# A change to a kernel

A Trainium2 kernel in raw Bass. Each change is traced through the code before it is run; then its result is given, and at the end why.

## The inputs

The reference program's inputs, by name, type and shape:

~~~text
x: float32 [12500, 256]
src: int32 [212500]
dst: int32 [212500]
L0_gnn_W_gcn: float32 [256, 64]
L0_gnn_b_gcn: float32 [64]
L0_gnn_g0: float32 [64]
L0_gnn_beta0: float32 [64]
L0_gnn_W1: float32 [64, 256]
L0_gnn_a_src1: float32 [4, 64]
L0_gnn_a_dst1: float32 [4, 64]
L0_gnn_b1: float32 [256]
L0_gnn_g1: float32 [256]
L0_gnn_beta1: float32 [256]
L0_gnn_W2: float32 [256, 256]
L0_gnn_a_src2: float32 [4, 64]
L0_gnn_a_dst2: float32 [4, 64]
L0_gnn_b2: float32 [256]
L0_gnn_g2: float32 [256]
L0_gnn_beta2: float32 [256]
L0_ffn_gamma: float32 [256]
L0_ffn_beta: float32 [256]
L0_ffn_Wr: float32 [256, 8]
L0_ffn_br: float32 [8]
L0_ffn_W1: float32 [8, 256, 512]
L0_ffn_b1: float32 [8, 512]
L0_ffn_W2: float32 [8, 512, 256]
L0_ffn_b2: float32 [8, 256]
~~~

## The kernel

This version passes the check below. Parts that the changes do not touch are left out, as marked.

~~~python
from contextlib import ExitStack
import concourse.bass as bass
from concourse import mybir
P = 128
F32 = mybir.dt.float32
BF16 = mybir.dt.bfloat16
I32 = mybir.dt.int32
U32 = mybir.dt.uint32
ALU = mybir.AluOpType
ACT = mybir.ActivationFunctionType
AX = mybir.AxisListType.X
MAX = bass.bass_isa.ReduceOp.max
HEADS, HID = 4, 64
FEAT = HEADS * HID
# ... lines 15 to 24 left out
    def __init__(self, eng, sem, start=0):
        self.eng, self.sem, self.start, self.n = eng, sem, start, 0
# ... lines 27 to 30 left out
def pace(eng, n, steps, ring=2):
    leads = [lead for _, lead in steps]
    low, high = -max(leads), n - min(leads)
    first = -(-(ring + max(0, -min(leads))) // ring)
    last = (n - max(leads)) // ring
    def turn(i, c, known):
        for fn, lead in steps:
            if not known or 0 <= ring * i + c + lead < n:
                fn(i, c + lead)
    first, last = (first, last) if last - first >= 2 else (n, n)
# ... lines 41 to 49 left out
    taken = []
    def __init__(self, nc, ctx, stage=""):
        self.nc, self.ctx, self.stage = nc, ctx, stage
    def sb(self, name, shape, dt=F32):
        return self.ctx.enter_context(self.nc.sbuf_tensor(self.stage + name, shape, dt))
    def ps(self, name, shape=(P, 512), dt=F32):
        return self.ctx.enter_context(self.nc.psum_tensor(self.stage + name, list(shape), dt))
    def sem(self, name):
        handle = self.nc.alloc_semaphore(name=name)
        Mem.taken.append(handle)
        return handle
# ... lines 61 to 64 left out
        Mem.taken = []
class Shapes:
    def __init__(self, n, e, experts, hidden):
        self.N, self.E = n, e
        self.NW = -(-n // P)
        self.TAIL = n - (self.NW - 1) * P
# ... lines 71 to 75 left out
        self.WB = next(b for b in (14, 7, 4, 2) if self.NW % b == 0)
        self.NB = self.NW // self.WB
        self.EX, self.HD = experts, hidden
# ... lines 79 to 82 left out
def wait(eng, sem, count):
    if not isinstance(count, int) or count > 0:
        eng.wait_ge(sem, count)
# ... lines 86 to 89 left out
    link(dve.scalar_tensor_tensor(out=var, in0=var, scalar=0.25, in1=var, op0=ALU.mult, op1=ALU.mult))
    link(dve.scalar_tensor_tensor(out=var, in0=st[:, :, 2], scalar=1.0 / FEAT, in1=var, op0=ALU.mult,
                                  op1=ALU.add))
    link(dve.scalar_tensor_tensor(out=var, in0=st[:, :, 5], scalar=1.0 / FEAT, in1=var, op0=ALU.mult,
                                  op1=ALU.add))
def one(n):
    return bass.ds(n, 1)
def at1(t, n):
    return t[:, bass.ds(n, 1), :].squeeze(1)
def build_constants(nc, M, K):
    ident = M.sb("ident", [P, P])
    ones = M.sb("ones", [P, P])
    zeros = M.sb("zeros", [P, WIDE])
    count_i = M.sb("count_i", [P, P], I32)
    count = M.sb("count", [P, P])
# ... lines 105 to 107 left out
    K.update(ident=ident, ones=ones, zeros=zeros, count=count, part=part, eps=eps)
    filled, counted = M.sem("const_filled"), M.sem("const_counted")
    with nc.Block() as block:
        @block.gpsimd
        def _(pool):
            pool.memset(ident[:, :], 0.0).then_inc(filled, 1)
            pool.wait_ge(filled, 1)
            pool.affine_select(out=ident[:, :], in_=ident[:, :], compare_op=ALU.not_equal, fill=1.0, base=0,
                               pattern=[[-1, P]], channel_multiplier=1)
            pool.iota(count_i[:, :], pattern=[[1, P]], base=0, channel_multiplier=0)
            pool.iota(part_i[:, :], pattern=[[1, 1]], base=0, channel_multiplier=1).then_inc(counted, 1)
        @block.vector
        def _(dve):
            dve.memset(ones[:, :], 1.0)
            dve.memset(zeros[:, :], 0.0)
            dve.memset(eps[:, :], EPS)
            dve.wait_ge(counted, 1)
            dve.tensor_copy(count[:, :], count_i[:, :])
            dve.tensor_copy(part[:, :], part_i[:, :])
def build_edge_tables(nc, M, K, S, src, dst, mod_rows):
    N, E, NG, NT, GT, LAST = S.N, S.E, S.NG, S.NT, S.GT, S.LAST
# ... lines 129 to 136 left out
    K.update(src_t=src_t, mod_t=mod_t, win_t=win_t, first_w=first_w, in_first=in_first, in_next=in_next,
             spread_ok=spread_ok, lead_w=lw)
    loaded_d, loaded_s, filled = M.sem("edge_dst_loaded"), M.sem("edge_src_loaded"), M.sem("edge_filled")
    step, rows_ready, padded = M.sem("edge_step"), M.sem("edge_rows_ready"), M.sem("edge_padded")
    stored, turned, taken = M.sem("edge_mod_stored"), M.sem("edge_turned"), M.sem("edge_taken")
    spread_max, spread_in = M.sem("edge_spread_max"), M.sem("edge_spread_in")
    with ExitStack() as scope:
        T = Mem(nc, scope)
# ... lines 145 to 191 left out
            def _(pool):
                pool.memset(raw_s[:, NT - 1, :], 0).then_inc(filled, 1)
                pool.wait_ge(spread_in, 1)
                pool.partition_all_reduce(widest[:, :], wide[:, :], GT, MAX).then_inc(spread_max, 1)
# ... lines 196 to 267 left out
def build_any_degrees(nc, M, K, S):
    NG, NW = S.NG, S.NW
    ok = K["spread_ok"]
    built, used, done, step = M.sem("deg_built"), M.sem("deg_used"), M.sem("deg_done"), M.sem("deg_step")
    Q = 4 * CH
    with ExitStack() as scope:
        T = Mem(nc, scope)
# ... lines 275 to 279 left out
        zb = T.sb("deg_zero", [P, P], BF16)
# ... lines 281 to 288 left out
                    dve.tensor_copy(cb[:, :], K["count"][:, :])
# ... lines 290 to 323 left out
def build_gcn_input(nc, M, K, S, x, W_gcn, mod_rows):
    N, NW, NWP, TAIL, WB, NB, NG = S.N, S.NW, S.NWP, S.TAIL, S.WB, S.NB, S.NG
    EIGHT = 8
    NO = NG // EIGHT
    feat = K["feat"]
    cleared, w_in, step = M.sem("gi_cleared"), M.sem("gi_weights"), M.sem("gi_step")
    x_in = [M.sem(f"gi_x{b}") for b in range(NB)]
    mods_in = [M.sem(f"gi_mods{b}") for b in range(2)]
    counted = M.sem("gi_counted")
    rooted, scaled = M.sem("gi_rooted"), M.sem("gi_scaled")
    staged, turned, copied = M.sem("gi_staged"), M.sem("gi_turned"), M.sem("gi_copied")
    product, placed = M.sem("gi_product"), M.sem("gi_placed")
    with ExitStack() as scope:
        T = Mem(nc, scope)
        wg = T.sb("w_gcn", [P, 2, HID])
        st = T.sb("gi_st", [P, NW, 6])
        mean, var = T.sb("gi_mean", [P, NW]), T.sb("gi_var", [P, NW])
        std = T.sb("gi_std", [P, NW])
        rstd = T.sb("gi_rstd", [P, NW])
# ... lines 343 to 349 left out
        def _(block):
            @block.sync
            def _(sp):
                sp.wait_ge(cleared, 1)
                for b in range(NB):
                    w0, w1 = b * WB, min((b + 1) * WB, NW - 1)
                    sp.dma_start(feat[:, w0:w1, 0:FEAT],
                                 x[w0 * P:w1 * P, :].rearrange("(w p) f -> p w f", p=P)).then_inc(x_in[b], 16)
                sp.dma_start(feat[0:TAIL, NW - 1, 0:FEAT], x[(NW - 1) * P:N, :]).then_inc(x_in[NB - 1], 16)
                sp.dma_start(wg[:, :, :], W_gcn.rearrange("(k p) f -> p k f", p=P)).then_inc(w_in, 16)
                def spread(i, c):
                    o = 2 * i + c
                    wait(sp, counted, EIGHT * (o - 1))
                    rows = mod_rows[bass.ds(o * EIGHT, EIGHT), :].rearrange("(a g) e -> a (g e)", a=1)
                    sp.dma_start(mods[:, c % 2, :, :].rearrange("p g e -> p (g e)"),
                                 rows.to_broadcast([P, EIGHT * GE])).then_inc(mods_in[c % 2], 16)
                pace(sp, NO, [(spread, 0)])
            @block.vector
            def _(dve):
                dve.memset(feat[:, NW - 1:NWP, :], 0.0).then_inc(cleared, 1)
# ... lines 370 to 378 stand in the diff
                def puts(i, c):
                    for slot in range(2):
                        w = 4 * i + 2 * c + slot
                        wait(dve, turned, w - 1)
                        dve.tensor_scalar(stage[:, slot, :], feat[:, bass.ds(w, 1), 0:FEAT].squeeze(1),
                                          mean[:, one(w)], rstd[:, bass.ds(w, 1)],
                                          ALU.subtract, ALU.mult).then_inc(staged, 1)
                def takes(i, c):
                    for slot in range(2):
                        w = 4 * i + 2 * c + slot
                        dve.wait_ge(product, w + 1)
                        dve.wait_ge(staged, w + 1)
# ... lines 391 to 409 left out
            def _(act):
                act.wait_ge(step, 6)
                act.activation(std[:, :], var[:, :], ACT.Sqrt, bias=K["eps"][:, 0:1]).then_inc(rooted, 1)
                def copy(i, c):
                    w, slot = 2 * i + c, c % 2
                    act.wait_ge(turned, w + 1)
                    wait(act, product, w - 1)
                    act.copy(xt[:, slot, :], ps_t[slot][:, 0:FEAT]).then_inc(copied, 1)
                pace(act, NW, [(copy, 0)])
            @block.tensor
            def _(pe):
                pe.wait_ge(w_in, 16)
                linear(pe, K, S, (2, P), stage, ps_t, xt, ps_o, wg, HID, staged, turned, copied, product, placed)
def build_fast_degrees(nc, M, K, S):
    NG, NW, NT, GT = S.NG, S.NW, S.NT, S.GT
    ok, tally = K["spread_ok"], K["tally"]
    names = "masked window_known turned taken done".split()
    masked, windows, turned, taken, done = [M.sem("fd_" + n) for n in names]
    with ExitStack() as scope:
        T = Mem(nc, scope, "fd_")
        share = T.sb("share", [P, 2, NG])
        at = T.sb("at", [GT, NT, 2, NW])
        next_w = T.sb("next_w", [GT, NT])
        rows = T.sb("rows", [GT, NT, 2, P])
# ... lines 434 to 472 left out
def build_gcn_table(nc, M, K, S, table):
    NW, WB, NB = S.NW, S.WB, S.NB
    feat = K["feat"]
    dinv = K["dinv"]
    step, rooted, placed, stored = [M.sem("gt_" + n) for n in "step rooted placed stored".split()]
    with nc.Block() as block:
        @block.vector
        def _(dve):
            link = Chain(dve, step)
            link(dve.tensor_scalar(K["deg"][:, :], K["deg"][:, :], 1.0, 1.0, ALU.add, ALU.max))
            dve.wait_ge(rooted, 1)
            link(dve.reciprocal(dinv[:, :], K["deg"][:, :]))
            for b in range(NB):
                v = feat[:, b * WB:(b + 1) * WB, 0:HID]
                dve.tensor_tensor(v, v, dinv[:, b * WB:(b + 1) * WB].unsqueeze(2).to_broadcast([P, WB, HID]),
                                  ALU.mult).then_inc(placed, 1)
        @block.scalar
        def _(act):
            act.wait_ge(step, 1)
            act.activation(K["deg"][:, :], K["deg"][:, :], ACT.Sqrt).then_inc(rooted, 1)
        @block.sync
        def _(sp):
            for b in range(NB):
                sp.wait_ge(placed, b + 1)
                rows = table[b * WB * P:(b + 1) * WB * P, :].rearrange("(w p) f -> p w f", p=P)
                sp.dma_start(rows, feat[:, b * WB:(b + 1) * WB, 0:HID]).then_inc(stored, 16)
            sp.wait_ge(stored, 16 * NB)
def linear(pe, K, S, parts, stage, ps_t, xt, ps_o, weights, width, staged, turned, copied, product, placed):
    def turn(i, c):
        w, slot = 2 * i + c, c % 2
# ... lines 503 to 508 left out
        w, slot = 2 * i + c, c % 2
# ... lines 510 to 516 left out
def edge_buffers(T, width, gat):
    B = dict(idx=T.sb("idx", [P, RING, CH], I32), rows=T.sb("rows", [P, RING, CH, width]),
             hot=T.sb("hot", [P, RING, CH, P]), ps_sum=[T.ps(f"ps_sum{i}") for i in range(2)])
# ... lines 520 to 525 left out
def fast_edges(L, M, K, S, B, table, mod_rows, width, gat):
    NG = S.NG
    feat = K["feat"]
    idx_staged, begun = M.sem(L + "idx_staged"), M.sem(L + "begun")
# ... lines 530 to 534 left out
        logit_step, weighed, msg_made = M.sem(L + "logit_step"), M.sem(L + "weighed"), M.sem(L + "msg_made")
# ... lines 536 to 622 left out
            dve.tensor_tensor(B["hot"][:, j, :, :], K["count"][:, :].unsqueeze(1).to_broadcast([P, CH, P]),
                              at1(K["mod_t"], g).unsqueeze(2).to_broadcast([P, CH, P]),
                              ALU.is_equal).then_inc(hot_built, 1)
# ... lines 626 to 633 left out
            link(dve.tensor_tensor(logit, B["rows"][:, j, :, FEAT:ROW], near[:, :, 0:HEADS], ALU.add))
# ... lines 635 to 643 left out
        steps = [(messages, 1), (add, -1), (logits, 2), (hots, 3)] if gat else [(add, 0), (hots, 3)]
# ... lines 645 to 653 left out
def any_edges(L, M, K, S, B, G, table, width, gat, maxima=False):
    NG, NW = S.NG, S.NW
    feat = K["feat"]
    names = ("step", "rows_in", "spread", "looked", "weighed", "summed", "window", "begun")
    step, rows_in, spread, looked, weighed, summed, window, begun = [M.sem(L + "any_" + n) for n in names]
# ... lines 659 to 708 left out
        count = K["count"][:, :].unsqueeze(1).to_broadcast([P, CH, P])
# ... lines 710 to 723 left out
            link(dve.tensor_tensor(B["hot"][:, 0, :, :], count, relc, ALU.is_equal))
# ... lines 725 to 732 left out
                link(dve.tensor_tensor(logit, B["rows"][:, 0, :, FEAT:ROW], near[:, :, 0:HEADS], ALU.add))
# ... lines 734 to 767 left out
        T = Mem(nc, scope, L)
# ... lines 769 to 781 left out
            def _(pool):
                either(pool, fast["gather"], slow["gather"])
            @block.scalar
            def _(act):
                either(act, fast["act"], slow["act"] if gat else None)
            @block.tensor
            def _(pe):
                either(pe, fast["pe"], slow["pe"])
            @block.vector
            def _(dve):
                either(dve, fast["dve"], slow["dve"])
            if gat:
                @block.sync
                def _(sp):
                    either(sp, fast["send_mods"], None)
def build_attention(nc, L, M, K, S, table):
    NW, NWP, NG = S.NW, S.NWP, S.NG
    feat = K["feat"]
    step, ranged, all_max, selfed = M.sem(L + "att_step"), M.sem(L + "att_ranged"), M.sem(L + "att_max"), M.sem(L + "att_self")
# ... lines 801 to 805 left out
        T = Mem(nc, scope, L + "att_")
# ... lines 807 to 814 left out
            def _(pool):
                pool.wait_ge(ranged, 1)
                pool.partition_all_reduce(all_[:, :], own[:, :], P, MAX).then_inc(all_max, 1)
# ... lines 818 to 832 left out
        T = Mem(nc, scope, L + "att_")
# ... lines 834 to 836 left out
        begun = M.sem(L + "att_begun")
        with nc.Block() as block:
            @block.gpsimd
            def _(pool):
                when(pool, flag, False, own_max["gather"])
            @block.tensor
            def _(pe):
                when(pe, flag, False, own_max["pe"])
            @block.vector
            def _(dve):
                def program(dve):
                    dve.tensor_copy(shift[:, 0:NW, :], feat[:, 0:NW, FEAT:ROW]).then_inc(begun, 1)
                    dve.wait_ge(begun, 1)
                    own_max["dve"](dve)
                when(dve, flag, False, program)
    with ExitStack() as scope:
        T = Mem(nc, scope, L + "att_")
# ... lines 854 to 859 left out
            def _(act):
                act.wait_ge(step, 9)
                act.activation(own_w[:, :, :], own_l[:, :, :], ACT.Exp).then_inc(selfed, 1)
# ... lines 863 to 885 left out
def build_batch_norm(nc, L, M, K, S, F, bias, gamma, beta, gat):
    N, NW, WB, NB, TAIL = S.N, S.NW, S.WB, S.NB, S.TAIL
    feat = K["feat"]
    params, rec_made, step = M.sem(L + "bn_params"), M.sem(L + "bn_rec"), M.sem(L + "bn_step")
    shaped, meaned, centred = M.sem(L + "bn_shaped"), M.sem(L + "bn_meaned"), M.sem(L + "bn_centred")
    squared, used, varied, rooted = (M.sem(L + "bn_squared"), M.sem(L + "bn_used"), M.sem(L + "bn_varied"),
                                     M.sem(L + "bn_rooted"))
    scale, offset = K["bn_scale"], K["bn_offset"]
    with ExitStack() as scope:
        T = Mem(nc, scope, L)
        bias_b = T.sb("bias_b", [P, F])
        mean = T.sb("mean", [P, F])
# ... lines 898 to 918 left out
            def _(sp):
                for to, x in ((bias_b, bias), (scale, gamma), (offset, beta)):
                    sp.dma_start(to[:, 0:F], x.rearrange("(a f) -> a f", a=1).to_broadcast([P, F])
                                 ).then_inc(params, 16)
# ... lines 923 to 956 left out
            def _(act):
                def squares(i, c):
                    b = 2 * i + c
                    act.wait_ge(centred, b + 1)
                    wait(act, used, b - 1)
                    act.activation(square[:, c % 2, :, :], batch(b), ACT.Square).then_inc(squared, 1)
                pace(act, NB, [(squares, 0)])
                act.wait_ge(varied, 1)
                act.activation(std[:, :], ps_v[:, 0:F], ACT.Sqrt, scale=1.0 / N, bias=K["eps"][:, 0:1]
                               ).then_inc(rooted, 1)
# ... lines 967 to 983 left out
def build_gat_input(nc, L, M, K, S, F, elu, W, a_src, a_dst, table):
    NW, WB, NB = S.NW, S.WB, S.NB
    feat, scale, offset = K["feat"], K["bn_scale"], K["bn_offset"]
# ... lines 987 to 991 left out
     product, placed, stored) = [M.sem(f"{L}gat_{n}") for n in sems]
    with ExitStack() as scope:
        T = Mem(nc, scope, L)
# ... lines 995 to 1024 left out
            def _(pool):
                pool.memset(heads[:, :, :], 0.0).then_inc(cleared, 1)
                def scaling(i, c):
                    n, slot = 2 * i + c, c % 2
                    wait(pool, shifted, n - 1)
                    pool.tensor_tensor(scl[:, slot, :], feat[:, one(n), 0:F].squeeze(1), scale[:, 0:F],
                                       ALU.mult).then_inc(scaled, 1)
                pace(pool, NW, [(scaling, 0)])
# ... lines 1033 to 1066 left out
                def expo(i, c):
                    n, slot = 2 * i + c, c % 2
                    act.wait_ge(clipped, n + 1)
                    wait(act, staged, n - 1)
                    act.activation(ex[:, slot, :], clp[:, slot, :], ACT.Exp).then_inc(exped, 1)
# ... lines 1072 to 1100 left out
def build_gnn(nc, M, K, S, x, src, dst, W_gcn, gcn, gats):
    mod_rows = nc.dram_tensor("mod_rows", (S.NG, GE), BF16).ap()
# ... lines 1103 to 1105 left out
    K["feat"] = M.sb("feat", [P, S.NWP, WIDE])
    with ExitStack() as scope:
        T = Mem(nc, scope)
# ... lines 1109 to 1124 left out
        for n, (W, a_src, a_dst, bias, gamma, beta) in enumerate(gats):
            L = f"gat{n}_"
            table = nc.dram_tensor(L + "table", (S.NW * P, ROW), F32).ap()
            build_gat_input(nc, L, T, K, S, W.shape[0], n > 0, W, a_src, a_dst, table)
            flag = build_attention(nc, L, T, K, S, table)
            build_edges(nc, L, T, K, S, table, mod_rows, ROW, True, flag)
            build_batch_norm(nc, L, T, K, S, FEAT, bias, gamma, beta, gat=True)
# ... lines 1132 to 1146 stand in the diff
        std2, rstd2 = T.sb("std2", [P, WB]), T.sb("rstd2", [P, WB])
# ... lines 1148 to 1164 stand in the diff
                for to, v in ((gm, gamma), (bt, beta), (brb, br)):
                    sp.dma_start(to[:, :], v.rearrange("(a f) -> a f", a=1).to_broadcast(
# ... lines 1167 to 1197 stand in the diff
                link = Chain(dve, step)
                def add_offset(b):
                    dve.wait_ge(scaled, b + 1)
                    dve.tensor_tensor(body(b), body(b), every(offset), ALU.add).then_inc(offset_in, 1)
# ... lines 1202 to 1217 stand in the diff
                    link(dve.tensor_tensor(var[:, :], var[:, :], rstd[:, :], ALU.mult))
                    dve.sem_inc(varied, 1)
                    dve.wait_ge(rooted, 2 * b + 2)
# ... lines 1221 to 1316 stand in the diff
        both = T.sb("both", [P, NW, EX])
        own = T.sb("own", [P, NW, EX])
        upto = [T.sb(f"upto{i}", [P, NW, EX]) for i in range(2)]
        slot = T.sb("slot", [P, NW, EX])
        picked = T.sb("picked", [P, NW, EX])
# ... lines 1322 to 1324 left out
        past, which = T.sb("past", [1, NS, EX - 1]), T.sb("which", [1, NS])
# ... lines 1326 to 1332 left out
        ps_own = [T.ps(f"own{i}") for i in range(2)]
        ps_pre = [T.ps(f"pre{i}") for i in range(2)]
        ps_p, ps_w = T.ps("p"), T.ps("w")
        def half(v, i):
# ... lines 1337 to 1343 stand in the diff
            @block.tensor
            def _(pe):
                pe.wait_ge(both_in, 1)
                pe.wait_ge(tri_in, 1)
# ... lines 1348 to 1351 left out
                mm.then_inc(sums_in, 1)
                for ps in (ps_p, ps_w):
                    pe.matmul(ps[:, 0:NS], K["zeros"][:, 0:P], K["zeros"][:, 0:NS], start=True, stop=False)
                def places(i, b):
                    pe.wait_ge(built, 2 * i + b + 1)
# ... lines 1357 to 1359 left out
                    mm.then_inc(used, 1)
                pace(pe, NW, [(places, 0)])
                for ps in (ps_p, ps_w):
                    mm = pe.matmul(ps[:, 0:NS], K["zeros"][:, 0:P], K["zeros"][:, 0:NS], start=False, stop=True)
                mm.then_inc(token_in, 1)
# ... lines 1365 to 1370 stand in the diff
                dve.tensor_copy(num[:, :], num_i[:, :])
                dve.tensor_copy(num_b[:, :], num_i[:, :])
                dve.wait_ge(sums_in, 1)
                for i in range(2):
                    dve.tensor_copy(half(own, i), halves(ps_own, i))
                    ins = dve.tensor_copy(half(upto[0], i), halves(ps_own, i))
                link(ins)
# ... lines 1378 to 1403 left out
                for i in range(2):
                    ins = dve.tensor_tensor(half(slot, i), half(slot, i), halves(ps_pre, i), ALU.add)
# ... lines 1406 to 1416 left out
                def marks(i, b):
                    w = 2 * i + b
                    wait(dve, used, w - 1)
                    for n in range(2):
                        at = at1(place, w)[:, n:n + 1]
                        dve.tensor_scalar(hot_p[:, b, n, :], num_b[:, 0:P], at, K["part"][:, 0:1], ALU.is_equal,
                                          ALU.mult)
                        dve.tensor_scalar(hot_w[:, b, n, :], num_b[:, 0:P], at, num[:, one(w)], ALU.is_equal,
                                          ALU.mult)
                        ins = dve.tensor_scalar(hot_c[:, b, n, :], num_b[:, 0:NS], at1(chunk, w)[:, n:n + 1], None,
                                                ALU.is_equal)
                    ins.then_inc(built, 1)
                pace(dve, NW, [(marks, 0)])
                dve.wait_ge(token_in, 1)
# ... lines 1431 to 1442 stand in the diff
        b1r = T.sb("b1r", [EX * HB, P])
        idx = T.sb("idx", [P, RING], I32)
        xg = T.sb("xg", [P, RING, FEAT])
        xt = T.sb("xt", [P, 2, 2, P])
        h = T.sb("h", [P, 2, HB, P])
        y = T.sb("y", [P, 2, FEAT])
# ... lines 1449 to 1456 stand in the diff
        with nc.Block() as block:
# ... lines 1458 to 1466 stand in the diff
                def store(i, c):
                    s = RING * i + c
                    sp.wait_ge(placed, s + 1)
                    sp.dma_start(y_rows[bass.ds(s * P, P), :], y[:, c % 2, :]).then_inc(stored[c % 2], 16)
                pace(sp, NS, [(store, 0)], RING)
                for j in range(2):
                    sp.wait_ge(stored[j], 16 * (NS // 2))
            @block.gpsimd
            def _(pool):
                def gather(i, c):
                    s = RING * i + c
                    pool.wait_ge(staged, s + 1)
                    wait(pool, turned, s - (RING - 1))
                    pool.sem_inc(begun, 1)
                    pool.indirect_dma_start(xg[:, c, :], None, xn_rows,
                                            bass.IndirectOffsetOnAxis(ap=idx[:, c:c + 1], axis=0)
                                            ).then_inc(gathered[c], 16)
                pace(pool, NS, [(gather, 0)], RING)
# ... lines 1485 to 1523 left out
            def _(act):
# ... lines 1525 to 1528 left out
                def gelus(i, c):
                    s, b = RING * i + c, c % 2
                    wait(act, down, s - 1)
                    act.wait_ge(up, s + 1)
                    for k in range(HB):
                        ins = act.activation(h[:, b, k, :], ps_h[b][:, k * P:(k + 1) * P], ACT.Gelu,
                                             bias=up_now[:, b, 2 * HD + k:2 * HD + k + 1])
                    ins.then_inc(acted, 1)
                pace(act, NS, [(gelus, 0), (stage, RING + 1)], RING)
            @block.vector
            def _(dve):
# ... lines 1540 to 1550 stand in the diff
                        dve.load(up_regs, K["expert_of"][0:1, bass.ds(s, RING)])
                    e = dve.snap(up_regs[c % RING], min_val=0, max_val=EX - 1)
                    wait(dve, acted, s - 1)
                    dve.tensor_copy(up_now[:, b, :], up_all[:, bass.ds(e, 1), :].squeeze(1))
                    dve.wait_ge(turned, s + 1)
                    dve.tensor_copy(xt[:, b, :, :], ps_t[b][:, 0:2 * P].rearrange("p (k t) -> p k t", k=2)
                                    ).then_inc(fed, 1)
                def take(i, c):
                    s, b = RING * i + c, c % 2
# ... lines 1560 to 1565 stand in the diff
                                      ALU.add).then_inc(placed, 1)
                pace(dve, NS, [(take, -1), (feed, 2)], RING)
def build_combine(nc, M, K, S, y_rows, out):
    N, NW, TAIL = S.N, S.NW, S.TAIL
    feat = K["feat"]
    names = "staged begun joined added stored".split()
    staged, begun, joined, added, stored = [M.sem("mix_" + n) for n in names]
    gathered = [M.sem(f"mix_gathered{j}") for j in range(RING)]
    with ExitStack() as scope:
        T = Mem(nc, scope, "mix_")
        idx = T.sb("idx", [P, RING, 2], I32)
        rows = T.sb("rows", [P, RING, 2, FEAT])
        with nc.Block() as block:
            @block.scalar
            def _(act):
                def stage(i, c):
                    j, w = c % RING, RING * i + c
                    wait(act, gathered[j], 32 * (i + c // RING))
                    act.copy(idx[:, j, :], at1(K["slot_of"], w)).then_inc(staged, 1)
                pace(act, NW, [(stage, 0)], RING)
# ... lines 1586 to 1603 left out
                    dve.scalar_tensor_tensor(out=v, in0=rows[:, c, 0, :], scalar=K["weight1"][:, one(w)], in1=v,
                                             op0=ALU.mult, op1=ALU.add).then_inc(joined, 1)
                    dve.wait_ge(joined, w + 1)
                    dve.scalar_tensor_tensor(out=v, in0=rows[:, c, 1, :], scalar=K["weight2"][:, one(w)], in1=v,
                                             op0=ALU.mult, op1=ALU.add).then_inc(added, 1)
                pace(dve, NW, [(mix, 0)], RING)
            @block.sync
            def _(sp):
                with sp.Fori(0, NW // 2 - 1) as t:
                    sp.wait_ge(added, 2 * t + 2)
                    sp.dma_start(out[bass.ds(t * 2 * P, 2 * P), :].rearrange("(w p) f -> p w f", p=P),
                                 feat[:, bass.ds(t * 2, 2), 0:FEAT]).then_inc(stored, 16)
                sp.wait_ge(added, NW)
                sp.dma_start(out[(NW - 2) * P:(NW - 1) * P, :], feat[:, NW - 2, 0:FEAT]).then_inc(stored, 16)
                sp.dma_start(out[(NW - 1) * P:N, :], feat[0:TAIL, NW - 1, 0:FEAT]).then_inc(stored, 16)
                sp.wait_ge(stored, 16 * (NW // 2 + 1))
def build(nc, x, src, dst, gnn, ffn, out):
    W_gcn, b_gcn, g0, beta0, W1, a_src1, a_dst1, b1, g1, beta1, W2, a_src2, a_dst2, b2, g2, beta2 = gnn
    gamma, beta, Wr, br, F1, c1, F2, c2 = ffn
    S = Shapes(x.shape[0], src.shape[0], Wr.shape[1], F1.shape[2])
    xn_rows = nc.dram_tensor("xn_rows", (S.NW * P, FEAT), F32).ap()
    y_rows = nc.dram_tensor("y_rows", (S.NS * P, FEAT), F32).ap()
    with ExitStack() as ctx:
        M, K = Mem(nc, ctx), {}
        build_gnn(nc, M, K, S, x, src, dst, W_gcn, (b_gcn, g0, beta0),
                  [(W1, a_src1, a_dst1, b1, g1, beta1), (W2, a_src2, a_dst2, b2, g2, beta2)])
        K["slot_of"] = M.sb("slot_of", [P, S.NW, 2], I32)
        K["token_of"] = M.sb("token_of", [P, S.NS], I32)
# ... lines 1632 to 1644 stand in the diff
_FFN = ["gamma", "beta", "Wr", "br", "W1", "b1", "W2", "b2"]
_INS = ["x", "src", "dst"] + ["L0_gnn_" + n for n in _GNN] + ["L0_ffn_" + n for n in _FFN]
# ... lines 1647 to 1664 left out
~~~

## The check

Each version is built for the chip and then run in the instruction-level simulator with its race detector on. The run must end, and the outputs must be finite and agree with the reference within bounds. A version can fail by a data race, a semaphore race, a deadlock, NaN or inf, wrong values, a read of memory that it has not written, or a refusal by the build. The simulator fills memory that was never written with NaN and refuses most reads of bytes that still belong to an earlier tile. The race detector takes semaphore waits and drains, with what follows from them, as order. Queue order serves between TensorE's matmuls and transposes, except in the row-tile case below; on another engine it does not order a compute instruction's write after an earlier compute instruction's read, whatever the distance. It also counts as data races, when nothing orders them, two engines on one PSUM bank and 32-partition quadrant, reads included; two matmuls from different row tiles of one tiling mode into one bank and quadrant; and two Pool instructions in which different Q7 cores both read or both write the same 16 partitions, the cores being counted from each operand's start partition. A wait on an engine's compute instruction covers its earlier compute instructions. Most reads of SBUF or PSUM bytes last written under another tensor's name are refused, padding included.

## Change 1, to the kernel above

~~~diff
--- before.py
+++ after.py
@@ -370,9 +370,10 @@
                 link = Chain(dve, step)
                 for b in range(NB):
                     dve.wait_ge(x_in[b], 16 * (1 + (b == NB - 1)))
-                    with dve.Fori(b * WB, (b + 1) * WB) as w:
-                        dve.bn_stats(at1(st, w), feat[:, one(w), 0:FEAT].squeeze(1)).then_inc(scaled, 1)
-                dve.wait_ge(scaled, NW)
+                    for w in range(b * WB, (b + 1) * WB):
+                        ins = dve.bn_stats(st[:, w, :], feat[:, w, 0:FEAT])
+                ins.then_inc(scaled, 1)
+                dve.wait_ge(scaled, 1)
                 spread_of(dve, link, st, mean[:, :], var[:, :])
                 dve.wait_ge(rooted, 1)
                 link(dve.reciprocal(rstd[:, :], std[:, :]))
@@ -1132,15 +1133,17 @@
             Mem.clear_signals(nc)
 def build_ffn_input(nc, M, K, S, x, gamma, beta, Wr, br, xn_rows):
     N, NW, WB, NB, TAIL, EX = S.N, S.NW, S.WB, S.NB, S.TAIL, S.EX
+    Z = 4
     feat, scale, offset = K["feat"], K["bn_scale"], K["bn_offset"]
-    names = ("params x_in cleared scaled offset_in clipped exped elued joined step varied rooted staged turned "
-             "copied product routed apart weighed stored").split()
-    (params, x_in, cleared, scaled, offset_in, clipped, exped, elued, joined, step, varied, rooted, staged, turned,
-     copied, product, routed, apart, weighed, stored) = [M.sem("ffi_" + n) for n in names]
+    names = ("params x_in cleared scaled offset_in clipped exped elued joined step varied rooted normed "
+             "stretched staged turned copied product routed taken").split()
+    (params, x_in, cleared, scaled, offset_in, clipped, exped, elued, joined, step, varied, rooted, normed,
+     stretched, staged, turned, copied, product, routed, taken) = [M.sem("ffi_" + n) for n in names]
+    stored = [M.sem(f"ffi_stored{j}") for j in range(Z)]
     with ExitStack() as scope:
         T = Mem(nc, scope, "ffi_")
         xr = T.sb("xr", [P, WB, FEAT])
-        z = T.sb("z", [P, 2, WB, FEAT])
+        z = T.sb("z", [P, Z, WB, FEAT])
         zt = T.sb("zt", [P, 2, 2, P])
         st = T.sb("st", [P, WB, 6])
         mean, var, std, rstd = [T.sb(n, [P, WB]) for n in ("mean", "var", "std", "rstd")]
@@ -1148,17 +1151,17 @@
         gm, bt = T.sb("gm", [P, FEAT]), T.sb("bt", [P, FEAT])
         wr = T.sb("wr", [P, 2, EX])
         brb = T.sb("brb", [P, EX])
-        lg, eq, score = T.sb("lg", [P, WB, EX]), T.sb("eq", [P, WB, EX]), T.sb("score", [P, WB, EX])
-        largest, first = T.sb("largest", [P, 2, WB]), T.sb("first", [P, WB])
-        diff, ge, gs = T.sb("diff", [P, WB]), T.sb("ge", [P, WB]), T.sb("gs", [P, WB])
         ps_t = [T.ps(f"pt{i}") for i in range(2)]
-        ps_l = T.ps("pl")
+        ps_l = [T.ps(f"pl{i}") for i in range(2)]
         def body(b):
             return feat[:, b * WB:(b + 1) * WB, 0:FEAT]
         def every(v):
             return v[:, :].unsqueeze(1).to_broadcast([P, WB, v.shape[1]])
-        def by_expert(v):
-            return v.unsqueeze(2).to_broadcast([P, WB, EX])
+        def turns(steps):
+            for t in range(-max(lead for _, lead in steps), NB - min(lead for _, lead in steps)):
+                for fn, lead in steps:
+                    if 0 <= t + lead < NB:
+                        fn(t + lead)
         with nc.Block() as block:
             @block.sync
             def _(sp):
@@ -1167,31 +1170,35 @@
                         [P, v.shape[0]])).then_inc(params, 16)
                 sp.dma_start(wr[:, :, :], Wr.rearrange("(k p) e -> p k e", p=P)).then_inc(params, 16)
                 sp.wait_ge(cleared, 1)
-                for b in range(NB + 1):
-                    if b < NB:
-                        wait(sp, joined, b)
-                        w0, w1 = b * WB, min((b + 1) * WB, NW - 1)
-                        sp.dma_start(xr[:, 0:w1 - w0, :],
-                                     x[w0 * P:w1 * P, :].rearrange("(w p) f -> p w f", p=P)).then_inc(x_in, 16)
-                        if b == NB - 1:
-                            sp.dma_start(xr[0:TAIL, WB - 1, :], x[(NW - 1) * P:N, :]).then_inc(x_in, 16)
-                    if b:
-                        sp.wait_ge(staged, b)
-                        rows = xn_rows[(b - 1) * WB * P:b * WB * P, :].rearrange("(w p) f -> p w f", p=P)
-                        sp.dma_start(rows, z[:, (b - 1) % 2, :, :]).then_inc(stored, 16)
-                sp.wait_ge(stored, 16 * NB)
+                def load(b):
+                    wait(sp, joined, b)
+                    w0, w1 = b * WB, min((b + 1) * WB, NW - 1)
+                    sp.dma_start(xr[:, 0:w1 - w0, :],
+                                 x[w0 * P:w1 * P, :].rearrange("(w p) f -> p w f", p=P)).then_inc(x_in, 16)
+                    if b == NB - 1:
+                        sp.dma_start(xr[0:TAIL, WB - 1, :], x[(NW - 1) * P:N, :]).then_inc(x_in, 16)
+                def store(b):
+                    sp.wait_ge(staged, b + 1)
+                    rows = xn_rows[b * WB * P:(b + 1) * WB * P, :].rearrange("(w p) f -> p w f", p=P)
+                    sp.dma_start(rows, z[:, b % Z, :, :]).then_inc(stored[b % Z], 16)
+                turns([(load, 2), (store, -1)])
+                for j in range(Z):
+                    wait(sp, stored[j], 16 * len(range(j, NB, Z)))
             @block.gpsimd
             def _(pool):
-                pool.memset(xr[:, :, :], 0.0).then_inc(cleared, 1)
                 def scaling(b):
                     pool.tensor_tensor(body(b), body(b), every(scale), ALU.mult).then_inc(scaled, 1)
-                scaling(0)
-                for b in range(NB):
-                    if b + 1 < NB:
-                        scaling(b + 1)
+                def add_x(b):
                     pool.wait_ge(elued, b + 1)
                     pool.wait_ge(x_in, 16 * (b + 1 + (b == NB - 1)))
                     pool.tensor_tensor(body(b), body(b), xr[:, :, :], ALU.add).then_inc(joined, 1)
+                def stretch(b):
+                    zb = z[:, b % Z, :, :]
+                    pool.wait_ge(normed, b + 1)
+                    pool.tensor_tensor(zb, zb, every(gm), ALU.mult).then_inc(stretched, 1)
+                pool.memset(xr[:, :, :], 0.0).then_inc(cleared, 1)
+                pool.wait_ge(params, 64)
+                turns([(scaling, 2), (add_x, 1), (stretch, 0)])
             @block.vector
             def _(dve):
                 dve.wait_ge(params, 64)
@@ -1202,16 +1209,16 @@
                 def elu(b):
                     dve.wait_ge(exped, b + 1)
                     dve.wait_ge(offset_in, b + 1)
-                    dve.scalar_tensor_tensor(out=body(b), in0=z[:, b % 2, :, :], scalar=-1.0, in1=body(b),
+                    dve.scalar_tensor_tensor(out=body(b), in0=z[:, b % Z, :, :], scalar=-1.0, in1=body(b),
                                              op0=ALU.add, op1=ALU.max).then_inc(elued, 1)
-                def norm(b):
-                    zb = z[:, b % 2, :, :]
+                def spread(b):
                     dve.wait_ge(joined, b + 1)
                     for w in range(WB):
                         ins = dve.bn_stats(st[:, w, :], body(b)[:, w, :])
                     link(ins)
                     spread_of(dve, link, st, mean[:, :], var[:, :])
                     dve.sem_inc(varied, 1)
+                def norm(b):
                     dve.wait_ge(rooted, 2 * b + 1)
                     link(dve.reciprocal(rstd[:, :], std[:, :]))
                     link(dve.tensor_tensor(var[:, :], var[:, :], rstd[:, :], ALU.mult))
@@ -1221,96 +1228,76 @@
                     link(dve.reciprocal(rstd2[:, :], std2[:, :]))
                     link(dve.tensor_tensor(rstd[:, :], rstd[:, :], rstd2[:, :], ALU.mult))
                     for w in range(WB):
-                        ins = dve.tensor_scalar(zb[:, w, :], body(b)[:, w, :], mean[:, w:w + 1], rstd[:, w:w + 1],
-                                                ALU.subtract, ALU.mult)
-                    link(ins)
-                    link(dve.tensor_tensor(zb, zb, every(gm), ALU.mult))
+                        ins = dve.tensor_scalar(z[:, b % Z, w, :], body(b)[:, w, :], mean[:, w:w + 1],
+                                                rstd[:, w:w + 1], ALU.subtract, ALU.mult)
+                    ins.then_inc(normed, 1)
+                    dve.wait_ge(normed, b + 1)
+                def add_beta(b):
+                    zb = z[:, b % Z, :, :]
+                    dve.wait_ge(stretched, b + 1)
                     dve.tensor_tensor(zb, zb, every(bt), ALU.add).then_inc(staged, 1)
-                def choose(b):
-                    at = slice(b * WB, (b + 1) * WB)
-                    count8 = K["count"][:, 0:EX].unsqueeze(1).to_broadcast([P, WB, EX])
+                def take(b):
                     dve.wait_ge(routed, b + 1)
-                    link(dve.tensor_tensor(lg[:, :, :], ps_l[:, 0:WB * EX].rearrange("p (w e) -> p w e", e=EX),
-                                           every(brb), ALU.add))
-                    for n, hot in enumerate((K["hot1"], K["hot2"])):
-                        link(dve.tensor_reduce(largest[:, n, :], lg[:, :, :], AX, ALU.max))
-                        link(dve.tensor_tensor(eq[:, :, :], lg[:, :, :], by_expert(largest[:, n, :]), ALU.is_equal))
-                        link(dve.scalar_tensor_tensor(out=score[:, :, :], in0=eq[:, :, :], scalar=-float(EX),
-                                                      in1=count8, op0=ALU.mult, op1=ALU.add))
-                        link(dve.tensor_reduce(first[:, :], score[:, :, :], AX, ALU.min))
-                        link(dve.tensor_tensor(hot[:, at, :], score[:, :, :], by_expert(first[:, :]), ALU.is_equal))
-                        if n == 0:
-                            link(dve.scalar_tensor_tensor(out=lg[:, :, :], in0=hot[:, at, :], scalar=-1.0e30,
-                                                          in1=lg[:, :, :], op0=ALU.mult, op1=ALU.add))
-                    dve.tensor_tensor(diff[:, :], largest[:, 1, :], largest[:, 0, :], ALU.subtract
-                                      ).then_inc(apart, 1)
-                    dve.wait_ge(weighed, b + 1)
-                    link(dve.tensor_scalar(gs[:, :], ge[:, :], 1.0, None, ALU.add))
-                    link(dve.reciprocal(K["weight1"][:, at], gs[:, :]))
-                    link(dve.tensor_tensor(K["weight2"][:, at], ge[:, :], K["weight1"][:, at], ALU.mult))
-                add_offset(0)
-                elu(0)
-                for b in range(NB):
-                    if b + 1 < NB:
-                        add_offset(b + 1)
-                    norm(b)
-                    if b + 1 < NB:
-                        elu(b + 1)
-                    choose(b)
+                    dve.tensor_tensor(K["logits"][:, b * WB:(b + 1) * WB, :],
+                                      ps_l[b % 2][:, 0:WB * EX].rearrange("p (w e) -> p w e", e=EX), every(brb),
+                                      ALU.add).then_inc(taken, 1)
+                turns([(spread, 0), (elu, 1), (norm, 0), (add_offset, 2), (add_beta, -1), (take, -2)])
             @block.scalar
             def _(act):
                 def expo(b):
-                    zb = z[:, b % 2, :, :]
+                    zb = z[:, b % Z, :, :]
                     act.wait_ge(offset_in, b + 1)
-                    wait(act, turned, (b - 1) * WB)
-                    wait(act, stored, 16 * (b - 1))
+                    wait(act, turned, (b - Z + 1) * WB)
+                    wait(act, stored[b % Z], 16 * (b // Z))
                     act.activation(zb, body(b), ACT.Relu, scale=-1.0).then_inc(clipped, 1)
                     act.wait_ge(clipped, b + 1)
                     act.activation(zb, zb, ACT.Exp, scale=-1.0).then_inc(exped, 1)
-                expo(0)
-                for b in range(NB):
-                    if b + 1 < NB:
-                        expo(b + 1)
+                def roots(b):
                     for n, to in enumerate((std, std2)):
                         act.wait_ge(varied, 2 * b + n + 1)
                         act.activation(to[:, :], var[:, :], ACT.Sqrt, bias=K["eps"][:, 0:1]).then_inc(rooted, 1)
+                def copies(b):
                     for w in range(WB):
                         n = b * WB + w
                         act.wait_ge(turned, n + 1)
                         wait(act, product, n - 1)
                         act.copy(zt[:, n % 2, :, :], ps_t[n % 2][:, 0:2 * P].rearrange(
                             "p (k t) -> p k t", k=2)).then_inc(copied, 1)
-                    act.wait_ge(apart, b + 1)
-                    act.activation(ge[:, :], diff[:, :], ACT.Exp).then_inc(weighed, 1)
+                turns([(roots, 0), (copies, -2), (expo, 2)])
             @block.tensor
             def _(pe):
                 pe.wait_ge(params, 64)
                 for b in range(NB):
                     pe.wait_ge(staged, b + 1)
+                    wait(pe, taken, b - 1)
                     for w in range(WB + 1):
                         n = b * WB + w
                         if w < WB:
                             wait(pe, copied, n - 1)
                             for k in range(2):
                                 mm = pe.transpose(ps_t[n % 2][:, k * P:(k + 1) * P],
-                                                  z[:, b % 2, w, k * P:(k + 1) * P], K["ident"][:, :])
+                                                  z[:, b % Z, w, k * P:(k + 1) * P], K["ident"][:, :])
                             mm.then_inc(turned, 1)
                         if w:
                             pe.wait_ge(copied, n)
                             for k in range(2):
-                                mm = pe.matmul(ps_l[:, (w - 1) * EX:w * EX], zt[:, (n - 1) % 2, k, :],
+                                mm = pe.matmul(ps_l[b % 2][:, (w - 1) * EX:w * EX], zt[:, (n - 1) % 2, k, :],
                                                wr[:, k, :], start=(k == 0), stop=(k == 1))
                             mm.then_inc(product, 1)
-                    pe.matmul(ps_l[:, WB * EX:WB * EX + 8], K["zeros"][:, 0:P], K["zeros"][:, 0:8], start=True,
-                              stop=True).then_inc(routed, 1)
-def build_routing(nc, M, K, S):
+                    pe.matmul(ps_l[b % 2][:, WB * EX:WB * EX + 8], K["zeros"][:, 0:P], K["zeros"][:, 0:8],
+                              start=True, stop=True).then_inc(routed, 1)
+def build_routing(nc, M, K, S, W1):
     NW, EX, NS = S.NW, S.EX, S.NS
     HALF = NW // 2
-    hots = (K["hot1"], K["hot2"])
-    names = "counted step tri_in both_in sums_in built used token_in".split()
-    counted, step, tri_in, both_in, sums_in, built, used, token_in = [M.sem("route_" + n) for n in names]
+    HD, up_all = S.HD, K["up_all"]
+    names = "counted step tri_in both_in sums_in built used token_in apart weighed w1_in".split()
+    counted, step, tri_in, both_in, sums_in, built, used, token_in, apart, weighed, w1_in = [
+        M.sem("route_" + n) for n in names]
     with ExitStack() as scope:
         T = Mem(nc, scope, "route_")
+        hots = [T.sb(f"hot{n}", [P, NW, EX]) for n in range(2)]
+        largest, first = T.sb("largest", [P, 2, NW]), T.sb("first", [P, NW])
+        diff, ge, gs = T.sb("diff", [P, NW]), T.sb("ge", [P, NW]), T.sb("gs", [P, NW])
         NUM = max(NS, P)
         num_i, num, num_b = T.sb("num_i", [P, NUM], I32), T.sb("num", [P, NUM]), T.sb("num_b", [P, NUM], BF16)
         tri = T.sb("tri", [P, P])
@@ -1337,7 +1324,37 @@
             return v[:, i * HALF:(i + 1) * HALF, :]
         def halves(ps, i):
             return ps[i][:, 0:HALF * EX].rearrange("p (w e) -> p w e", e=EX)
+        def choose(dve, link):
+            lg, eq, score = K["logits"], slot, picked
+            def by_expert(v):
+                return v.unsqueeze(2).to_broadcast([P, NW, EX])
+            count8 = K["count"][:, 0:EX].unsqueeze(1).to_broadcast([P, NW, EX])
+            for n, hot in enumerate(hots):
+                link(dve.tensor_reduce(largest[:, n, :], lg[:, :, :], AX, ALU.max))
+                link(dve.tensor_tensor(eq[:, :, :], lg[:, :, :], by_expert(largest[:, n, :]), ALU.is_equal))
+                link(dve.scalar_tensor_tensor(out=score[:, :, :], in0=eq[:, :, :], scalar=-float(EX), in1=count8,
+                                              op0=ALU.mult, op1=ALU.add))
+                link(dve.tensor_reduce(first[:, :], score[:, :, :], AX, ALU.min))
+                link(dve.tensor_tensor(hot[:, :, :], score[:, :, :], by_expert(first[:, :]), ALU.is_equal))
+                if n == 0:
+                    link(dve.scalar_tensor_tensor(out=lg[:, :, :], in0=hot[:, :, :], scalar=-1.0e30,
+                                                  in1=lg[:, :, :], op0=ALU.mult, op1=ALU.add))
+            dve.tensor_tensor(diff[:, :], largest[:, 1, :], largest[:, 0, :], ALU.subtract).then_inc(apart, 1)
+            dve.wait_ge(weighed, 1)
+            link(dve.tensor_scalar(gs[:, :], ge[:, :], 1.0, None, ALU.add))
+            link(dve.reciprocal(K["weight1"][:, :], gs[:, :]))
+            link(dve.tensor_tensor(K["weight2"][:, :], ge[:, :], K["weight1"][:, :], ALU.mult))
         with nc.Block() as block:
+            @block.scalar
+            def _(act):
+                act.wait_ge(apart, 1)
+                act.activation(ge[:, :], diff[:, :], ACT.Exp).then_inc(weighed, 1)
+            @block.sync
+            def _(sp):
+                for e in range(EX):
+                    sp.dma_start(up_all[:, e, 0:2 * HD].rearrange("p (k h) -> p k h", k=2),
+                                 W1[e].rearrange("(k p) h -> p k h", p=P)).then_inc(w1_in, 16)
+                sp.wait_ge(w1_in, 16 * EX)
             @block.gpsimd
             def _(pool):
                 pool.iota(num_i[:, :], pattern=[[1, NUM]], base=0, channel_multiplier=0).then_inc(counted, 1)
@@ -1365,6 +1382,7 @@
             @block.vector
             def _(dve):
                 link = Chain(dve, step)
+                choose(dve, link)
                 dve.tensor_scalar(tri[:, :], K["count"][:, :], K["part"][:, 0:1], None, ALU.is_gt).then_inc(tri_in, 1)
                 dve.tensor_tensor(both[:, :, :], hots[0][:, :, :], hots[1][:, :, :], ALU.add).then_inc(both_in, 1)
                 dve.wait_ge(counted, 1)
@@ -1431,12 +1449,12 @@
                 link(dve.tensor_copy(token_f[:, :], ps_p[:, 0:NS]))
                 dve.scalar_tensor_tensor(out=K["token_of"][:, :], in0=ps_w[:, 0:NS], scalar=float(P),
                                          in1=token_f[:, :], op0=ALU.mult, op1=ALU.add)
-def build_experts(nc, M, K, S, W1, b1, W2, b2, xn_rows, y_rows):
+def build_experts(nc, M, K, S, b1, W2, b2, xn_rows, y_rows):
     EX, HD, NS = S.EX, S.HD, S.NS
     HB = HD // P
     with ExitStack() as scope:
         T = Mem(nc, scope, "ffn_")
-        up_all = T.sb("up_all", [P, EX, 2 * HD + HB])
+        up_all = K["up_all"]
         up_now = T.sb("up_now", [P, 2, 2 * HD + HB])
         w2 = T.sb("w2", [P, EX, HB, FEAT])
         b2b = T.sb("b2b", [P, EX, FEAT])
@@ -1449,8 +1467,8 @@
         ps_t = [T.ps(f"pt{i}") for i in range(2)]
         ps_h = [T.ps(f"ph{i}") for i in range(2)]
         ps_y = [T.ps(f"py{i}") for i in range(2)]
-        names = "w1_in w2_in b1_in b1_turned b1_got staged begun turned fed up acted down placed".split()
-        (w1_in, w2_in, b1_in, b1_turned, b1_got, staged, begun, turned, fed, up, acted, down,
+        names = "w2_in b1_in b1_turned b1_got staged begun turned fed up acted down placed".split()
+        (w2_in, b1_in, b1_turned, b1_got, staged, begun, turned, fed, up, acted, down,
          placed) = [M.sem("ffn_" + n) for n in names]
         gathered = [M.sem(f"ffn_gathered{j}") for j in range(RING)]
         stored = [M.sem(f"ffn_stored{j}") for j in range(2)]
@@ -1458,9 +1476,6 @@
             @block.sync
             def _(sp):
                 sp.dma_start(b1r[:, :], b1.rearrange("e (k p) -> (e k) p", p=P)).then_inc(b1_in, 16)
-                for e in range(EX):
-                    sp.dma_start(up_all[:, e, 0:2 * HD].rearrange("p (k h) -> p k h", k=2),
-                                 W1[e].rearrange("(k p) h -> p k h", p=P)).then_inc(w1_in, 16)
                 for e in range(EX):
                     sp.dma_start(w2[:, e, :, :], W2[e].rearrange("(k p) f -> p k f", p=P)).then_inc(w2_in, 16)
                     sp.dma_start(b2b[:, e, :], b2[e:e + 1, :].to_broadcast([P, FEAT])).then_inc(w2_in, 16)
@@ -1540,11 +1555,9 @@
                 up_regs = [dve.alloc_register(f"ffn_up_e{j}") for j in range(RING)]
                 down_regs = [dve.alloc_register(f"ffn_down_e{j}") for j in range(RING)]
                 dve.wait_ge(b1_turned, 1)
-                dve.wait_ge(w1_in, 16 * EX)
                 dve.tensor_copy(up_all[:, :, 2 * HD:], ps_y[0][:, 0:EX * HB].rearrange("p (e k) -> p e k", k=HB)
                                 ).then_inc(b1_got, 1)
                 dve.wait_ge(b1_got, 1)
-                dve.wait_ge(w2_in, 32 * EX)
                 def feed(i, c):
                     s, b = RING * i + c, c % 2
                     if c % RING == 0:
@@ -1560,6 +1573,8 @@
                     if c % RING == 0:
                         dve.load(down_regs, K["expert_of"][0:1, bass.ds(s, RING)])
                     e = dve.snap(down_regs[c % RING], min_val=0, max_val=EX - 1)
+                    if isinstance(s, int) and s == 0:
+                        dve.wait_ge(w2_in, 32 * EX)
                     dve.wait_ge(down, s + 1)
                     wait(dve, stored[b], 16 * (RING // 2 * i + c // 2))
                     dve.tensor_tensor(y[:, b, :], ps_y[b][:, 0:FEAT], b2b[:, bass.ds(e, 1), :].squeeze(1),
@@ -1632,13 +1647,11 @@
         K["expert_of"] = M.sb("expert_of", [1, S.NS], I32)
         for n in (1, 2):
             K[f"weight{n}"] = M.sb(f"weight{n}", [P, S.NW])
-        with ExitStack() as scope:
-            T = Mem(nc, scope)
-            for n in (1, 2):
-                K[f"hot{n}"] = T.sb(f"hot{n}", [P, S.NW, S.EX])
-            build_ffn_input(nc, T, K, S, x, gamma, beta, Wr, br, xn_rows)
-            build_routing(nc, T, K, S)
-        build_experts(nc, M, K, S, F1, c1, F2, c2, xn_rows, y_rows)
+        K["logits"] = M.sb("logits", [P, S.NW, S.EX])
+        build_ffn_input(nc, M, K, S, x, gamma, beta, Wr, br, xn_rows)
+        K["up_all"] = M.sb("up_all", [P, S.EX, 2 * S.HD + S.HD // P])
+        build_routing(nc, M, K, S, F1)
+        build_experts(nc, M, K, S, c1, F2, c2, xn_rows, y_rows)
         build_combine(nc, M, K, S, y_rows, out)
 _GNN = ["W_gcn", "b_gcn", "g0", "beta0", "W1", "a_src1", "a_dst1", "b1", "g1", "beta1", "W2", "a_src2", "a_dst2",
         "b2", "g2", "beta2"]
~~~

### Trace

1. Hunks in order.
- GCN input: the `Fori` over `bn_stats` becomes a Python loop, `scaled` rises once, and the wait is 1.
- FFN input: `Z = 4`, so `z` has four slots. `stored` becomes four semaphores, `normed`, `stretched` and `taken` are new, and `ps_l` is two banks. The small choice buffers go.
- `turns` schedules SP, Pool, DVE and ACT with leads. The gamma product moves to Pool (`stretch`), and `norm` splits into `spread`, `norm` and `add_beta`. `choose` becomes `take`, which writes `K["logits"]`.
- Routing: local `hots`, `choose` over all windows in `slot` and `picked`, an ACT Exp, and SP loading `up_all`.
- Experts: `w1_in` is gone, and the DVE wait for `w2_in` moves into `take` at s = 0.
- `build`: `logits` and `up_all` are persistent.

2. GCN statistics. `ins` after the last b is the `bn_stats` of window NW-1. `wait_ge(scaled, 1)` covers every earlier DVE instruction. `act.wait_ge(step, 6)` counts Chain links, and no link was added there. The output `st[:, w, :]` is [P, 6], as `at1` gave. Closed.

3. Turn orders, by hand.
- DVE: t=-2 `add_offset(0)`. t=-1 `elu(0)`, `add_offset(1)`. t=0 `spread(0)`, `elu(1)`, `norm(0)`, `add_offset(2)`. t=1 adds `add_beta(0)` at its end, and t=2 ends with `add_beta(1)`, `take(0)`.
- ACT: t=-2 `expo(0)`, t=-1 `expo(1)`, t=0 `roots(0)`, `expo(2)`, t=2 `roots(2)`, `copies(0)`, `expo(4)`.
- Pool: `scaling(0)`; `scaling(1)`, `add_x(0)`; `scaling(2)`, `add_x(1)`, `stretch(0)`.
- SP: load 0, load 1, load 2, then load 3 with store 0.

4. Is there a cycle at the start? `elu(0)` needs exped 1, which needs offset_in 1 and scaled 1, both free. `spread(0)` needs joined 1, from `add_x(0)` after elued 1 and x_in 16. `elu(1)` needs `expo(1)`, which needs offset_in 2 from t=-1. `norm(0)` needs rooted 1, and `roots(0)` follows `expo(1)`. `add_offset(2)` needs scaled 3, which Pool gives before its wait on normed. No cycle.

5. Middle trip, t = 2. `spread(2)` needs joined 3, so elued 3, done at t=1. `elu(3)` needs exped 4 from `expo(3)`, with offset_in 4 from DVE t=1. `take(0)` needs routed 1, so `copies(0)`, which ACT reaches after `roots(2)`. `norm(2)` precedes `take(0)`, so the roots are released. `expo(4)` waits turned WB, reached during `copies(0)`, and stored[0] at 16. SP `store(0)` sits behind load 3 (joined 3), which `add_x(2)` gives. PE batch 2 wants taken 1, and DVE issues `take(0)` at t=2, before `add_beta(2)` at t=3. Open paths only.

6. Last trips. t=NB runs `add_beta(NB-1)` and `take(NB-2)`, and t=NB+1 runs `take(NB-1)`. ACT's range also ends at NB+1 with `copies(NB-1)`. SP's last store is at t=NB. The closing counts `16 * len(range(j, NB, Z))` equal each slot's stores, and `wait` skips a zero.

7. Is a `z` slot rewritten early? `expo(b)` waits turned (b-3)*WB, which is every transpose of batch b-4, and stored[b%4] at 16*(b//4), which is that batch's store. Those transposes followed staged, thus `add_beta` and `stretch`. Within a batch, `norm` overwrites `z` after `elu` read it. Queue order is not enough on DVE, but elued leads to Pool `add_x`, then joined, then `wait_ge(joined, b + 1)` in `spread(b)`. The Pool product follows normed, and `add_beta` follows stretched.

8. Single buffers mean, var, rstd, st. `spread(b+1)` overwrites mean and var after `norm(b)` ended in `wait_ge(normed, b + 1)`, and that covers the `tensor_scalar` reads. ACT's reads of var ended before rooted 2b+2. `varied` is 2b+1 after `spread(b)` and 2b+2 inside `norm(b)`, with no other increment between.

9. xr and parameters. `load(b)` waits joined b, so `add_x(b-1)` has read xr. Pool waits params 64 before using `gm`; its memset and `cleared` come first, and SP issues the four parameter DMAs before waiting for `cleared`, so no cycle. The last batch issues two x DMAs and the wait is 16*(NB+1). All Pool operands are in SBUF and start at partition 0, so the Q7 core shares match.

10. PSUM. There are two `pt` and two `pl` banks. PE batch b writes `ps_l[b % 2]` after taken b-1, which means `take(b-2)` has read it. `take(b)` waits for routed, on a later matmul than every product in that bank. While it reads, PE writes the other bank. The dummy columns WB*EX to WB*EX+8 end at most at 14*EX+8, inside 512 for a small EX.

11. Routing choice. Every step in `choose` is linked except `diff`, which raises `apart`. ACT waits for it, and DVE waits for `weighed`. `slot` and `picked` are written before they are read, and later writes follow linked reads. Does any other engine wait on a fixed `step` value, now 14 higher? The printed Pool and PE lines wait on none; four PE lines are unseen. `logits` is fully written by the NB `take` calls, one WB range each, and `build_constants` likewise ends on unwaited DVE copies that later blocks read.

12. `up_all`. It is allocated after the FFN scope closes, whose SP waited for all stores. SP fills 0:2*HD of each expert and waits 16*EX. Experts write the tail 2*HD: before `b1_got`, ahead of `feed`. Names agree, since the tensor object is the same.

13. The moved `w2_in` wait. In `pace`, first = ceil((4+1)/4) = 2 if RING is 4, and a short run falls wholly into plain turns, so `take` should meet an integer s of 0 (the unrolled part, lines 41 to 49, is left out). It guards `b2b`. Does TensorE read `w2` under its own wait? Formerly the DVE wait preceded every `feed`, so `fed` could have ordered it; now `take(0)` comes after `down`. The PE block is left out; elsewhere PE waits itself for its weights (`pe.wait_ge(w_in, 16)`, `pe.wait_ge(params, 64)`). This stays open on unseen lines.

14. Space. In the FFN input `z` doubles to 56 KiB at WB 14, while the hot tables and choice buffers go. The total cannot be formed from the printed lines. The experts gain only `logits`. Semaphores grow by about six on the printed names.

15. Weighing. No printed line gives a fault. The riskiest new access is the reuse of `z` by `expo`, closed by `wait(act, turned, (b - Z + 1) * WB)` and the per-slot `stored` wait. The remaining doubt is TensorE's read of `w2`, a race if the unseen block leaned on the DVE wait. The forecast is a pass.

Verdict before the run: it passes the check (chance of passing: 80 in 100).

### Result

The version passed the check.

## Why change 1 passed

A near version failed with a semaphore race:

~~~text
SemaphoreRace: Activation (I-8833) waits for semaphore $120 ffi_stored >= 16, which can be met by SP (I-8228) (incremented it to 16) and also by SP (I-8232) (incremented it to 32): on hardware the wait may pass after either.
~~~

From that version to this one:

~~~diff
--- before.py
+++ after.py
@@ -1137,7 +1137,8 @@
     feat, scale, offset = K["feat"], K["bn_scale"], K["bn_offset"]
     names = ("params x_in cleared scaled offset_in clipped exped elued joined step varied rooted normed "
-             "stretched staged turned copied product routed taken stored").split()
+             "stretched staged turned copied product routed taken").split()
     (params, x_in, cleared, scaled, offset_in, clipped, exped, elued, joined, step, varied, rooted, normed,
-     stretched, staged, turned, copied, product, routed, taken, stored) = [M.sem("ffi_" + n) for n in names]
+     stretched, staged, turned, copied, product, routed, taken) = [M.sem("ffi_" + n) for n in names]
+    stored = [M.sem(f"ffi_stored{j}") for j in range(Z)]
     with ExitStack() as scope:
         T = Mem(nc, scope, "ffi_")
@@ -1180,7 +1181,8 @@
                     sp.wait_ge(staged, b + 1)
                     rows = xn_rows[b * WB * P:(b + 1) * WB * P, :].rearrange("(w p) f -> p w f", p=P)
-                    sp.dma_start(rows, z[:, b % Z, :, :]).then_inc(stored, 16)
+                    sp.dma_start(rows, z[:, b % Z, :, :]).then_inc(stored[b % Z], 16)
                 turns([(load, 2), (store, -1)])
-                sp.wait_ge(stored, 16 * NB)
+                for j in range(Z):
+                    wait(sp, stored[j], 16 * len(range(j, NB, Z)))
             @block.gpsimd
             def _(pool):
@@ -1247,5 +1249,5 @@
                     act.wait_ge(offset_in, b + 1)
                     wait(act, turned, (b - Z + 1) * WB)
-                    wait(act, stored, 16 * (b - Z + 1))
+                    wait(act, stored[b % Z], 16 * (b // Z))
                     act.activation(zb, body(b), ACT.Relu, scale=-1.0).then_inc(clipped, 1)
                     act.wait_ge(clipped, b + 1)
~~~

The easiest place to break was the return of a `z` slot. ACT's `expo(4)` rewrites slot 0, so `store(0)` must have finished reading it.

The near version counted all stores on one `stored`. There `expo(4)` waited for 16 * (4 - 4 + 1) = 16. By then `roots(1)` had been issued, so batch 1 could reach `staged` and SP could start `store(1)` with nothing waiting for `store(0)`. Increments to 16 and to 32 could both meet the wait. The message's I-8228 and I-8232 are likely stores 0 and 1.

The rule is in the message. The Trainium skill's DMA page adds that each store's increment arrives in parts from up to 16 engines, so two in flight can fill one count before the first has landed.

This version waits `wait(act, stored[b % Z], 16 * (b // Z))`. The next store on `stored[0]` is `store(4)`. It needs `staged` 5, hence `norm(4)` and `roots(4)`, which ACT issues after `expo(4)` has passed. So one store per semaphore is open at each such wait.

The earlier kernel's shared `stored` was protected by ACT's order: `expo(2)` waited for 16 before ACT issued the roots of batch 1, so `store(1)` could not yet start.

The trace in hindsight. The forecast was right. Step 7 decided it: it closed the slot reuse as a memory order with the per-slot wait. No step asked whether two open stores could meet one count, the fault the near version shows, so the risk was only partly closed.

Step 11 is false in "four PE lines are unseen": two left-out spans in that PE block hold 4 + 3 = 7 lines.

Steps 11, 13 and 14 rested on left-out lines. The pass settles, for the checker, that no unseen wait on `step` broke, that TensorE's `w2` reads are ordered, and that space suffices. It does not settle the first two of these for the chip.

To carry over. When a change lets a second DMA start before the first one has completed and before a waiter has seen it complete, check whether both increment the semaphore of that wait. Give each buffer slot its own semaphore, and confirm that the slot's next DMA cannot start until the wait has passed or the DMAs that it counts have completed.
